# A change to a kernel

A Trainium2 kernel in raw Bass. Each change is traced through the code before it is run; then its result is given, and at the end why.

## The inputs

From the reference program:

~~~python
kernel_name = 'mk_dlrm_tower_d1_rec_r8_f5af3c'
~~~

The reference program's inputs, by name, type and shape:

~~~text
dense_ctx: float32 [2048, 16]
ids: int32 [2048, 27]
tbl_0: float32 [1000, 128]
tbl_1: float32 [1250, 128]
tbl_2: float32 [1000, 128]
tbl_3: float32 [1000, 128]
tbl_4: float32 [1250, 128]
tbl_5: float32 [1250, 128]
tbl_6: float32 [125000, 128]
tbl_7: float32 [12500, 128]
tbl_8: float32 [1250, 128]
tbl_9: float32 [12500, 128]
tbl_10: float32 [1250, 128]
tbl_11: float32 [1250, 128]
tbl_12: float32 [1250, 128]
tbl_13: float32 [1250, 128]
tbl_14: float32 [1250, 128]
tbl_15: float32 [12500, 128]
tbl_16: float32 [1000, 128]
tbl_17: float32 [12500, 128]
tbl_18: float32 [1000, 128]
tbl_19: float32 [12500, 128]
tbl_20: float32 [1000, 128]
tbl_21: float32 [1250, 128]
tbl_22: float32 [12500, 128]
tbl_23: float32 [1000, 128]
tbl_24: float32 [1000, 128]
tbl_25: float32 [1000, 128]
tbl_26: float32 [1000, 128]
W_top1: float32 [367, 512]
b_top1: float32 [512]
W_top2: float32 [512, 256]
b_top2: float32 [256]
W_top3: float32 [256, 1]
~~~

## The kernel

This version passes the check below. Parts that the changes do not touch are left out, as marked.

~~~python
from contextlib import ExitStack
import numpy as np
import concourse.bass as bass
from concourse import mybir
F32 = mybir.dt.float32
F32R = mybir.dt.float32r
I32 = mybir.dt.int32
ALU = mybir.AluOpType
ACT = mybir.ActivationFunctionType
P = 128
B, NF, D, CTX = 2048, 27, 128, 16
H1, H2 = 512, 256
TILES = 2
PAIRS = B // (TILES * P)
W = TILES * P
SIZES = [1000, 1250, 1000, 1000, 1250, 1250, 125000, 12500, 1250, 12500, 1250, 1250, 1250, 1250,
         1250, 12500, 1000, 12500, 1000, 12500, 1000, 1250, 12500, 1000, 1000, 1000, 1000]
MM_ROWS, CH = 1000, 8
MP = MM_ROWS // CH
NM = 10
MM_TABLES = [f for f in range(NF) if SIZES[f] == MM_ROWS][:NM]
XR, XCH, XHALVES = 1250, 10, 2
XH = XCH // XHALVES
X = SIZES.index(XR)
IDS_TABLES = MM_TABLES + [X]
GATHERED = [f for f in range(NF) if f not in IDS_TABLES]
NG = len(GATHERED)
SLOTS = GATHERED + IDS_TABLES
PARTS = 2
OH = 4
EMB_STAGES = 6
NE = NM + XHALVES
ACT_ONEHOTS = (3, 6)
LOOK_TABLES = 2
LOOK = NM // LOOK_TABLES
TR = [range(0, 4), range(4, 8), range(8, 12), range(12, 16)]
NT = len(TR)
BUILT = NM - len(ACT_ONEHOTS)
XJOB = LOOK
JOBS = LOOK + 1 + TILES * NT
EMB_BANKS = 4
BANK = [k % EMB_BANKS for k in range(JOBS)]
BY_DVE = (LOOK + 1) * [0] + TILES * [0, 1, 0, 1]
DVE_JOBS = sum(BY_DVE)
ACT_JOBS = JOBS - DVE_JOBS
IDS = [range(0, 2), range(2, OH), range(OH, NM + 1)]
CALLS_AFTER = [{3: 6}, {3: 8}]
def ids_part(k):
    return sum(k >= part.stop for part in IDS)
def row_job(t, k):
    return LOOK + 1 + t * NT + k
NJ = NF - 1
Q, G = 4, 32
SHIFTS, RUN = NF // 2, 9
PAIRS_CH = SHIFTS * RUN
KCH = NF // RUN
CTX_CH = [P - PAIRS_CH, CTX - (P - PAIRS_CH), 0]
K1 = [PAIRS_CH + n for n in CTX_CH]
JEXT = NF + SHIFTS
SLOT = NF
COLS = 32
MLP_JOBS = 6
BANKS = 2
N1, N2 = H1 // P, H2 // P
LAST_LAYERS = [("z", 0), ("h1", 0), ("h2", 0), ("z", 1), ("y", 0), ("h1", 1), ("h2", 1), ("y", 1)]
def first_layer_rows():
    rows = []
    for c in range(KCH):
# ... lines 69 to 75 left out
def dlrm_tower(nc, ids, ids_mm, ident_in, dense_ctx, tables, W1, b1, W2, b2, W3, out):
    with ExitStack() as ctx:
        def sb(name, shape, dt):
            return ctx.enter_context(nc.sbuf_tensor(name, shape, dt))
        def ps(name, shape):
            return ctx.enter_context(nc.psum_tensor(name, shape, F32))
        def sem(name):
            return ctx.enter_context(nc.semaphore(name))
        def sb_view(tile, first, dims, start=0, count=P):
            full = tile[:]
            pitch = full.ap[0][0]
            return bass.AP(full.tensor, start * pitch + first, [[pitch, count], *dims])
        ident = sb("ident", [P, P], F32)
        row_of = sb("row_of", [P, CH + XCH], F32)
        row_of_i = sb("row_of_i", [P, CH + XCH], I32)
        w1_sb = sb("w1_sb", [P, KCH, H1], F32)
        w2_sb = sb("w2_sb", [P, N1, H2], F32)
        w3_sb = sb("w3_sb", [P, N2], F32)
        b1_sb = sb("b1_sb", [P, N1], F32)
        b2_sb = sb("b2_sb", [P, N2], F32)
# ... lines 96 to 100 left out
        ids_b = sb("ids_b", [P, NM + 1, W], I32)
        onehot = sb("onehot", [P, OH, CH, W], F32R)
# ... lines 103 to 105 left out
        zT = sb("zT", [P, KCH, W], F32)
        h1 = sb("h1", [P, N1, W], F32)
        h2 = sb("h2", [P, N2, W], F32)
        y = sb("y", [1, W], F32)
        y_last = sb("y_last", [1, W], F32)
        stage = [sb_view(embT, t * (P * SLOT + COLS - NF) + k * CH * D, [[1, CH * D]])
                 for t in range(TILES) for k in range(EMB_STAGES // TILES)] + [
            turned[:, 0:CH * D], sb_view(h1, 0, [[1, CH * D]]),
            sb_view(w1_sb, 0, [[1, CH * D]]), sb_view(w2_sb, 0, [[1, CH * D]])]
        x_stage = turned[:, 0:XCH * D]
        emb_ps = [ps(f"emb_ps{k}", [P, 512]) for k in range(EMB_BANKS)]
        gram_ps = ps("gram_ps", [P, G * COLS])
        mlp_ps = [ps(f"mlp_ps{k}", [P, 512]) for k in range(2)]
# ... lines 119 to 129 left out
        s_row = sem("s_row")
        s_pad = sem("s_pad")
        s_idx = [sem(f"s_idx{t}") for t in range(TILES)]
        s_ids = [sem(f"s_ids{h}") for h in range(len(IDS))]
        s_ctx = sem("s_ctx")
        s_rows = [[sem(f"s_rows{t}_{k}") for k in range(NT)] for t in range(TILES)]
        pool_waited = sem("pool_waited")
        gathers_written = sem("gathers_written")
        sp_waited = sem("sp_waited")
        s_onehot = sem("s_onehot")
        s_away = sem("s_away")
        onehot_act = sem("onehot_act")
        s_looked = sem("s_looked")
        emb_filled = sem("emb_filled")
        emb_act = sem("emb_act")
        emb_dve = sem("emb_dve")
        gram_filled = sem("gram_filled")
        s_turned = sem("s_turned")
        s_ext = sem("s_ext")
        s_z = sem("s_z")
        mlp_filled = sem("mlp_filled")
        mlp_moved = sem("mlp_moved")
        s_out = sem("s_out")
        def past(eng, s, value):
            if not (isinstance(value, int) and value <= 0):
                eng.wait_ge(s, value)
        def sweep(eng, body):
            body(0, True, False)
            with eng.Fori(1, PAIRS - 1) as p:
                body(p, False, False)
            body(PAIRS - 1, False, True)
        def wait_moved(eng, p, job):
            by_dve = sum(BY_DVE[:job + 1])
            if BY_DVE[job]:
                eng.wait_ge(emb_dve, p * DVE_JOBS + by_dve)
            else:
                eng.wait_ge(emb_act, p * ACT_JOBS + job + 1 - by_dve)
        def looked(p, k):
            if isinstance(p, int) and p == 0:
                return k + 1
            return p * (LOOK + 1) + k
        def slot_free(eng, p, e):
            if e % LOOK_TABLES:
                eng.wait_ge(emb_filled, p * JOBS + e // LOOK_TABLES + 1)
            else:
                eng.wait_ge(s_looked, looked(p, e // LOOK_TABLES))
# ... lines 176 to 187 left out
        def load_in_two(eng, dst, src, landed):
            n = src.shape[0]
            for a, b in ((0, n // 16 * 16), (n // 16 * 16, n)):
                if a < b:
                    eng.dma_start(dst[a:b, :], src[a:b, :]).then_inc(landed, 16)
        block = ctx.enter_context(nc.Block())
        @block.sync
        def _(sp):
            def load_ids(p, h):
                a, b = IDS[h].start, IDS[h].stop
                src = ids_mm[bass.ds(p, 1), a * W:b * W].rearrange("one n -> (one n)")
                sp.dma_start(ids_b[:, a:b, :].rearrange("p f w -> p (f w)"), src.partition_broadcast(P)
                             ).then_inc(s_ids[h], 16)
            def ids_read(p, h):
                if isinstance(p, int) and p == 0:
                    done = IDS[h].stop if h < 2 else NM
                    sp.wait_ge(onehot_act, sum(f < done for f in ACT_ONEHOTS))
                    sp.wait_ge(s_onehot, done - sum(f < done for f in ACT_ONEHOTS))
                else:
                    sp.wait_ge(s_onehot, BUILT + (p - 1) * NE + (IDS[h].stop if h < 2 else NE))
            def load_idx(p, t):
                sp.dma_start(idx[:, t, :], ids[bass.ts(p * TILES + t, P), :]).then_inc(s_idx[t], 16)
            def load_table(k):
                src = tables[MM_TABLES[k]].rearrange("(p c) d -> p (c d)", c=CH)
                load_in_two(sp, stage[k], src, s_stage[k])
            def store_y(p, y):
                sp.dma_start(out[bass.ts(p, W), :].rearrange("n o -> o n"), y[:]).then_inc(s_out, 16)
            sp.sem_inc(s_out, 16)
            load_idx(0, 0)
# ... lines 217 to 242 left out
            def body(p, first, last):
                if not last and not first:
                    for h in range(2):
                        ids_read(p, h)
                        load_ids(p + 1, h)
                if first:
                    sp.wait_ge(s_pad, 1)
                past(sp, mlp_filled, (p - 1) * MLP_JOBS + TILES)
                src = dense_ctx[bass.ts(p, W), :].rearrange("(t p) c -> p t c", p=P)
                for c in range(KCH):
                    if CTX_CH[c]:
                        at = sum(CTX_CH[:c])
                        sp.dma_start(z[:, :, c, PAIRS_CH:PAIRS_CH + CTX_CH[c]], src[:, :, at:at + CTX_CH[c]]
                                     ).then_inc(s_ctx, 16)
                if not last:
                    for t in range(TILES):
                        for k in range(NT):
                            sp.wait_ge(s_rows[t][k], (p + 1) * 16 * len(TR[k]))
                            sp.sem_inc(sp_waited, 1)
                        if first:
                            sp.wait_ge(s_x, 16 * TILES)
                        load_idx(p + 1, t)
                        if t == 0:
                            ids_read(p, 2)
                            load_ids(p + 1, 2)
                if not first:
                    sp.wait_ge(mlp_moved, BANKS + p * MLP_JOBS)
                    store_y(p - 1, y)
            sweep(sp, body)
            sp.wait_ge(mlp_moved, BANKS + (PAIRS - 1) * MLP_JOBS + len(LAST_LAYERS))
            store_y(PAIRS - 1, y_last)
            sp.wait_ge(s_out, (PAIRS + 1) * 16)
        @block.gpsimd
        def _(pool):
            pool.iota(row_of_i[:, 0:CH], [[1, CH]], base=0, channel_multiplier=CH).then_inc(s_rowi, 1)
            pool.iota(row_of_i[:, CH:], [[1, XCH]], base=0, channel_multiplier=XCH).then_inc(s_rowi, 1)
            def one_queued(n):
                past(pool, gathers_written, n - 1)
# ... lines 281 to 303 left out
            def body(p, first, last):
                extra = 0 if first else TILES
                for t in range(TILES):
                    pool.wait_ge(s_idx[t], (p + 1) * 16)
                    for k in range(NT):
                        past(pool, emb_filled, (p - 1) * JOBS + row_job(t, k) + 1)
                        pool.sem_inc(pool_waited, 1)
                        keep_step(p, t, k)
                        for n in TR[k]:
                            f = GATHERED[n]
                            one_queued((p * TILES + t) * NG + n + (TILES if first and t else extra))
                            pool.indirect_dma_start(rows[:, t, n, :], None, tables[f],
                                                    bass.IndirectOffsetOnAxis(idx[:, t, f:f + 1], 0),
                                                    engine_sem=gathers_written
                                                    ).then_inc(s_rows[t][k], 16)
                    if first and t == 0:
                        pool.wait_ge(s_idx[1], 16)
                        for t2 in range(TILES):
                            one_queued(NG + t2)
                            pool.indirect_dma_start(x_rows[:, t2, :], None, tables[X],
                                                    bass.IndirectOffsetOnAxis(idx[:, t2, X:X + 1], 0),
                                                    engine_sem=gathers_written
                                                    ).then_inc(s_x, 16)
            sweep(pool, body)
        @block.scalar
        def _(act):
            def split_high(k):
                act.wait_ge(s_stage[k], 32)
                nc.scalar.activation(parts[0:MP, k, 0, :], stage[k][0:MP, :], ACT.Copy).then_inc(s_high, 1)
            def split_x_high():
                act.wait_ge(s_x_stage, 32)
                nc.scalar.activation(x_parts[0:MP, 0, :], x_stage[0:MP, :], ACT.Copy).then_inc(s_x_high, 1)
            def make_onehot(f):
                act.wait_ge(s_row, 1)
                act.wait_ge(s_ids[ids_part(f)], 16)
                if f >= OH:
                    slot_free(act, 0, f - OH)
                for c in range(CH):
                    nc.scalar.activation(onehot[:, f % OH, c, :], ids_b[:, f, :], ACT.Abs,
                                         bias=row_of[:, c:c + 1], scale=-1.0).then_inc(s_away, 1)
                act.wait_ge(s_away, CH * (ACT_ONEHOTS.index(f) + 1))
                nc.scalar.activation(onehot[:, f % OH], onehot[:, f % OH].bitcast(F32), ACT.Relu,
                                     bias=1.0, scale=-1.0).then_inc(onehot_act, 1)
            def move_lookup(p, k):
                act.wait_ge(emb_filled, p * JOBS + k + 1)
                if isinstance(p, int) and p == 0 and k == 0:
                    act.wait_ge(s_low, EMB_STAGES)
                nc.scalar.activation(*lookup_views(k), ACT.Copy).then_inc(emb_act, 1)
            def move_x(p):
                act.wait_ge(emb_filled, p * JOBS + XJOB + 1)
                nc.scalar.activation(*x_views(), ACT.Copy).then_inc(emb_act, 1)
            def move_rows(p, t, k):
                act.wait_ge(emb_filled, p * JOBS + row_job(t, k) + 1)
                nc.scalar.activation(*row_views(t, k), ACT.Copy).then_inc(emb_act, 1)
            def move_z(p, t):
                act.wait_ge(mlp_filled, p * MLP_JOBS + t + 1)
                nc.scalar.activation(zT[:, :, t * P:(t + 1) * P],
                                     mlp_ps[t][:, 0:KCH * P].rearrange("k (c b) -> k c b", c=KCH),
                                     ACT.Copy).then_inc(mlp_moved, 1)
            def bias_relu(dst, bias, p, job, ns):
                act.wait_ge(mlp_filled, p * MLP_JOBS + job + 1)
                for m, n in enumerate(ns):
                    last = nc.scalar.activation(dst[:, n, :], mlp_ps[job % 2][:, m * W:(m + 1) * W], ACT.Relu,
                                                bias=bias[:, n:n + 1])
                last.then_inc(mlp_moved, 1)
            def move_y(p):
                act.wait_ge(mlp_filled, (p + 1) * MLP_JOBS)
                act.wait_ge(s_out, (p + 1) * 16)
                nc.scalar.activation(y[:], mlp_ps[1][0:1, 0:W], ACT.Copy).then_inc(mlp_moved, 1)
            def last_layers(kind, t):
                job = LAST_LAYERS.index((kind, t))
                act.wait_ge(mlp_filled, (PAIRS - 1) * MLP_JOBS + job + 1)
                src, cols = mlp_ps[job % 2], bass.ts(t, P)
                if kind == "z":
                    done = nc.scalar.activation(zT[:, :, cols], src[:, 0:KCH * P].rearrange("k (c b) -> k c b", c=KCH),
                                                ACT.Copy)
                elif kind == "y":
                    done = nc.scalar.activation(y_last[:, cols], src[0:1, 0:P], ACT.Copy)
                else:
                    dst, bias, count = (h1, b1_sb, N1) if kind == "h1" else (h2, b2_sb, N2)
                    for n in range(count):
                        done = nc.scalar.activation(dst[:, n, cols], src[:, bass.ts(n, P)], ACT.Relu,
                                                    bias=bias[:, n:n + 1])
                done.then_inc(mlp_moved, 1)
            def layers(p, step):
                if step == 0:
                    move_z(p, 1)
                elif step == 1:
                    act.wait_ge(s_const, 16 * 4)
                    bias_relu(h1, b1_sb, p, 2, (0, 1))
                elif step == 2:
                    bias_relu(h1, b1_sb, p, 3, (2, 3))
                elif step == 3:
                    bias_relu(h2, b2_sb, p, 4, (0, 1))
                else:
                    move_y(p)
            act.sem_inc(mlp_moved, BANKS)
            for k in range(NM):
                if k in ACT_ONEHOTS:
                    make_onehot(k)
                split_high(k)
                if k >= NM - 2:
                    move_lookup(0, k - NM + 2)
            def body(p, first, last):
                for k in range(2 if first else 0, LOOK):
                    move_lookup(p, k)
                    if not first and k == 0:
                        layers(p - 1, 0)
                    if not first and k == 2:
                        layers(p - 1, 1)
                move_x(p)
                for t in range(TILES):
                    for k in range(NT):
                        if not BY_DVE[row_job(t, k)]:
                            if last and t and k == NT - 2:
                                layers(p - 1, 3)
                                layers(p - 1, 4)
                                last_layers("z", 0)
                            move_rows(p, t, k)
                    if not first and not (last and t):
                        layers(p - 1, 2 + t)
                    if first and t == 0:
                        split_x_high()
                if not last:
                    if not first:
                        layers(p - 1, 4)
                    move_z(p, 0)
            sweep(act, body)
            for kind, t in LAST_LAYERS[1:]:
                last_layers(kind, t)
        @block.vector
        def _(dve):
            def split_low(k):
                dve.wait_ge(s_stage[k], 32)
                dve.wait_ge(s_high, k + 1)
                nc.vector.tensor_tensor(parts[0:MP, k, 1, :], stage[k][0:MP, :],
                                        parts[0:MP, k, 0, :].bitcast(F32), ALU.subtract).then_inc(s_low, 1)
            def split_x_low():
                dve.wait_ge(s_x_stage, 32)
                dve.wait_ge(s_x_high, 1)
                nc.vector.tensor_tensor(x_parts[0:MP, 1, :], x_stage[0:MP, :],
                                        x_parts[0:MP, 0, :].bitcast(F32), ALU.subtract).then_inc(s_x_low, 1)
            def make_onehot(k):
                dve.wait_ge(s_ids[ids_part(k)], 16)
                if k >= OH:
                    slot_free(dve, 0, k - OH)
                for c in range(CH):
                    last = nc.vector.tensor_scalar(onehot[:, k % OH, c, :], ids_b[:, k, :], row_of[:, c:c + 1], None,
                                                   ALU.is_equal)
                last.then_inc(s_onehot, 1)
            def make_two(p, k):
                dve.wait_ge(s_ids[ids_part(k)], (p + 1) * 16)
                if k >= OH:
                    slot_free(dve, p, k + 1 - OH)
                else:
                    held = NM if isinstance(p, int) and p == 1 else NE
                    slot_free(dve, p - 1, [e for e in range(held) if e % OH == k + 1][-1])
                for c in range(CH):
                    last = nc.vector.tensor_scalar(onehot[:, k % OH:k % OH + LOOK_TABLES, c, :],
                                                   ids_b[:, k:k + LOOK_TABLES, :], row_of[:, c:c + 1], None,
                                                   ALU.is_equal)
                last.then_inc(s_onehot, LOOK_TABLES)
            def make_half(p, h):
                slot_free(dve, p, NM + h - OH)
# ... lines 468 to 472 left out
            def move_rows(p, t, k):
                dve.wait_ge(emb_filled, p * JOBS + row_job(t, k) + 1)
                nc.vector.tensor_copy(*row_views(t, k)).then_inc(emb_dve, 1)
            def flip(p, t):
                dve.wait_ge(gram_filled, p * TILES + t + 1)
                past(dve, s_z, p * TILES + t)
                nc.vector.transpose(turned[:, 0:NJ * G], gram_ps[:].rearrange("p (g j) -> p j g", g=G)[:, 0:NJ, :]
                                    ).then_inc(s_turned, 1)
            def fill_z(p, t):
                dve.wait_ge(s_turned, p * TILES + t + 1)
                nc.vector.tensor_copy(turned[:, NF * 32:], turned[:, 0:SHIFTS * 32]).then_inc(s_ext, 1)
                nc.vector.tensor_copy(sb_view(turned, NJ * 32 + NJ - SHIFTS, [[1, SHIFTS]]),
                                      sb_view(turned, (NJ - SHIFTS) * 32 + NJ, [[32, SHIFTS]])
                                      ).then_inc(s_ext, 1)
                dve.wait_ge(s_ext, (p * TILES + t + 1) * 2)
                src = sb_view(turned, 32, [[33 * RUN, KCH], [32, SHIFTS], [33, RUN]])
                dst = z[:, t, :, 0:PAIRS_CH].rearrange("b c (s r) -> b c s r", r=RUN)
                nc.vector.tensor_copy(dst, src).then_inc(s_z, 1)
            dve.memset(z[:, :, 1:, PAIRS_CH:], 0.0).then_inc(s_pad, 1)
            dve.wait_ge(s_rowi, 2)
            nc.vector.tensor_copy(row_of[:], row_of_i[:]).then_inc(s_row, 1)
            dve.memset(embT[:, :, P * SLOT:], 0.0).then_inc(s_pad, 1)
            dve.wait_ge(s_row, 1)
            make_onehot(0)
            make_onehot(1)
            split_low(0)
            split_low(1)
            make_onehot(2)
            split_low(2)
            split_low(3)
            for k in range(OH, NM):
                if k not in ACT_ONEHOTS:
                    make_onehot(k)
                split_low(k)
            def body(p, first, last):
                if not first:
                    flip(p - 1, 1)
                    fill_z(p - 1, 1)
                    for k in range(OH, NM, LOOK_TABLES):
                        make_two(p, k)
                    for h in range(XHALVES):
                        make_half(p, h)
                if not last and not first:
                    make_two(p + 1, 0)
                for t in range(TILES):
                    for k in range(NT):
                        if BY_DVE[row_job(t, k)]:
                            if last and t and k == 3:
                                fill_z(p, 0)
                            move_rows(p, t, k)
                    if t and not last:
                        fill_z(p, 0)
                    if first and t == 0:
                        split_x_low()
                        dve.wait_ge(s_x_low, 1)
                    if first and t:
                        make_two(p + 1, 0)
                    if not last and not first and t == 0:
                        make_two(p + 1, LOOK_TABLES)
                    if t == 0:
                        flip(p, 0)
                if first:
                    make_two(p + 1, LOOK_TABLES)
            sweep(dve, body)
            flip(PAIRS - 1, 1)
            fill_z(PAIRS - 1, 1)
        @block.tensor
        def _(pe):
            def bank_free(p, job):
                before = [j for j in range(job) if BANK[j] == BANK[job]]
                if before and not before[-1] < row_job(1, 0) <= job:
                    wait_moved(pe, p, before[-1])
            def lookup(p, k):
                bank_free(p, k)
                for m in range(LOOK_TABLES):
                    f = k * LOOK_TABLES + m
                    if isinstance(p, int) and p == 0:
                        pe.wait_ge(s_high, f + 1)
                        if f in ACT_ONEHOTS:
                            pe.wait_ge(onehot_act, ACT_ONEHOTS.index(f) + 1)
                        else:
                            pe.wait_ge(s_onehot, sum(k not in ACT_ONEHOTS for k in range(f + 1)))
                    elif m == 0:
                        pe.wait_ge(s_onehot, BUILT + (p - 1) * NE + f + LOOK_TABLES)
                    for part in range(PARTS):
                        if part and isinstance(p, int) and p == 0:
                            pe.wait_ge(s_low, f + 1)
                        for c in range(CH):
                            last = nc.tensor.matmul(emb_ps[BANK[k]][:, m * W:(m + 1) * W],
# ... lines 562 to 564 left out
                                                    stop=(c == CH - 1 and part == PARTS - 1))
                    last.then_inc(emb_filled if m else s_looked, 1)
            def lookup_x(p):
                bank_free(p, XJOB)
                pe.wait_ge(s_x_low, 1)
                for h in range(XHALVES):
                    pe.wait_ge(s_onehot, BUILT + (p - 1) * NE + NM + h + 1)
                    for part in range(PARTS):
                        for c in range(XH):
                            at = (h * XH + c) * D
# ... lines 575 to 586 left out
            def transpose_rows(p, t, k):
                bank = emb_ps[BANK[row_job(t, k)]]
                bank_free(p, row_job(t, k))
                pe.wait_ge(s_rows[t][k], (p + 1) * 16 * len(TR[k]))
                for m, n in enumerate(TR[k]):
                    done = nc.tensor.transpose(bank[:, m * P:(m + 1) * P], rows[:, t, n, :], ident[:])
                done.then_inc(emb_filled, 1)
            def gram(p, t, gs=range(G)):
                if 0 in gs:
                    emb_moved(p, t)
                    past(pe, s_turned, p * TILES + t)
                for g in gs:
                    for q in range(Q):
                        at = (g * Q + q) * SLOT
                        last = nc.tensor.matmul(gram_ps[q * COLS:(q + 1) * COLS, g * COLS:g * COLS + NJ],
                                                embT[:, t, at:at + COLS], embT[:, t, at:at + NJ],
                                                start=True, stop=True)
                if G - 1 in gs:
                    last.then_inc(gram_filled, 1)
            def transpose_z(p, t):
                pe.wait_ge(s_z, p * TILES + t + 1)
                pe.wait_ge(s_ctx, (p + 1) * 16 * sum(n > 0 for n in CTX_CH))
                pe.wait_ge(mlp_moved, p * MLP_JOBS + t + 1)
                for c in range(KCH):
                    last = nc.tensor.transpose(mlp_ps[t][:, c * P:(c + 1) * P], z[:, t, c, :], ident[:])
                last.then_inc(mlp_filled, 1)
# ... lines 613 to 622 left out
            def first_layer_rest(p, call):
                first_layer(p, 1, call)
            def second_layer(p, call):
# ... lines 626 to 630 left out
                if call == N2 * N1 - 1:
                    done.then_inc(mlp_filled, 1)
            def third_layer(p):
                pe.wait_ge(mlp_moved, BANKS + p * MLP_JOBS + 5)
                for m in range(N2):
                    done = nc.tensor.matmul(mlp_ps[1][0:1, 0:W], w3_sb[:, m:m + 1], h2[:, m, :],
                                            start=(m == 0), stop=(m == N2 - 1))
                done.then_inc(mlp_filled, 1)
            def last_layers(kind, t, ns=range(N1)):
                job, cols = LAST_LAYERS.index((kind, t)), bass.ts(t, P)
                dst = mlp_ps[job % 2]
                source = {"h1": "z", "h2": "h1", "y": "h2"}.get(kind)
                before = max(job - BANKS, LAST_LAYERS.index((source, t)) if source else job - BANKS)
                pe.wait_ge(mlp_moved, BANKS + (PAIRS - 1) * MLP_JOBS + before + 1)
                if kind == "z":
                    pe.wait_ge(s_z, (PAIRS - 1) * TILES + t + 1)
                    if t == 0:
                        pe.wait_ge(s_ctx, PAIRS * 16 * sum(n > 0 for n in CTX_CH))
                    for c in range(KCH):
                        done = nc.tensor.transpose(dst[:, c * P:(c + 1) * P], z[:, t, c, :], ident[:])
                elif kind == "h1":
                    for n in ns:
                        for c in range(KCH):
                            done = nc.tensor.matmul(dst[:, bass.ts(n, P)], w1_sb[0:K1[c], c, n * P:(n + 1) * P],
                                                    zT[0:K1[c], c, cols], start=(c == 0), stop=(c == KCH - 1))
                elif kind == "h2":
                    for m in range(N2):
                        for n in range(N1):
                            done = nc.tensor.matmul(dst[:, bass.ts(m, P)], w2_sb[:, n, m * P:(m + 1) * P],
                                                    h1[:, n, cols], start=(n == 0), stop=(n == N1 - 1))
                else:
                    for m in range(N2):
                        done = nc.tensor.matmul(dst[0:1, 0:P], w3_sb[:, m:m + 1], h2[:, m, cols],
                                                start=(m == 0), stop=(m == N2 - 1))
                if kind != "h1" or N1 - 1 in ns:
                    done.then_inc(mlp_filled, 1)
            def emb_moved(p, t):
                done = [row_job(t, k) for k in range(NT)]
                wait_moved(pe, p, max(j for j in done if BY_DVE[j]))
                wait_moved(pe, p, max(j for j in done if not BY_DVE[j]))
            def lookups(p, first, last):
                for k in range(LOOK):
                    lookup(p, k)
                    if not first and k == 0:
                        transpose_z(p - 1, 1)
                    if not first and k == 2:
                        pe.wait_ge(s_w1, 16 * sum(1 + (n % 16 > 0) for n in K1))
                        pe.wait_ge(s_const, 16 * 4)
                        for call in range(2 * KCH):
                            first_layer(p - 1, 0, call)
                if first:
                    transpose_x()
                else:
                    lookup_x(p)
            def last_rows(p):
                transpose_rows(p, 1, 0)
                for call in range(N2 * N1):
                    second_layer(p - 1, call)
                transpose_rows(p, 1, 1)
                third_layer(p - 1)
                last_layers("z", 0)
                transpose_rows(p, 1, 2)
                transpose_rows(p, 1, 3)
                last_layers("h1", 0, range(0, N1 // 2))
                gram(p, 1, range(0, G // 2))
                last_layers("h1", 0, range(N1 // 2, N1))
                gram(p, 1, range(G // 2, G))
                last_layers("h2", 0)
            def body(p, first, last):
                lookups(p, first, last)
                if first:
                    pe.wait_ge(s_ident, 16)
                    pe.wait_ge(s_pad, 2)
                for t in range(TILES):
                    if last and t:
                        last_rows(p)
                    else:
                        calls = 0
                        for k in range(NT):
                            transpose_rows(p, t, k)
                            for _ in range(0 if first else CALLS_AFTER[t].get(k, 0)):
                                (first_layer_rest, second_layer)[t](p - 1, calls)
                                calls += 1
                        gram(p, t)
                if not first and not last:
                    third_layer(p - 1)
                if not last:
                    transpose_z(p, 0)
            sweep(pe, body)
            for kind, t in LAST_LAYERS[3:]:
                last_layers(kind, t)
def kernel(**inputs):
    import concourse.bacc as bacc
    from concourse.bass_utils import run_bass_kernel_spmd
    nc = bacc.Bacc("TRN2", target_bir_lowering=False, num_devices=1)
    arrays = {}
    def give(name, a):
        a = np.ascontiguousarray(a)
        arrays[name] = a
        return nc.dram_tensor(name, a.shape, mybir.dt.from_np(a.dtype), kind="ExternalInput").ap()
# ... lines 731 to 734 left out
    ident = give("in_ident", np.eye(P, dtype=np.float32))
# ... lines 736 to 739 left out
    out = nc.dram_tensor("out", (B, 1), F32, kind="ExternalOutput").ap()
# ... lines 741 to 744 left out
~~~

## The check

Each version is built for the chip and then run in the instruction-level simulator with its race detector on. The run must end, and the outputs must be finite and agree with the reference within bounds. A version can fail by a data race, a semaphore race, a deadlock, NaN or inf, wrong values, a read of memory that it has not written, or a refusal by the build. The simulator fills memory that was never written with NaN and refuses most reads of bytes that still belong to an earlier tile.

## Change 1, to the kernel above

~~~diff
--- before.py
+++ after.py
@@ -30,12 +30,10 @@
 OH = 4
 EMB_STAGES = 6
 NE = NM + XHALVES
-ACT_ONEHOTS = (3, 6)
 LOOK_TABLES = 2
 LOOK = NM // LOOK_TABLES
 TR = [range(0, 4), range(4, 8), range(8, 12), range(12, 16)]
 NT = len(TR)
-BUILT = NM - len(ACT_ONEHOTS)
 XJOB = LOOK
 JOBS = LOOK + 1 + TILES * NT
 EMB_BANKS = 4
@@ -61,8 +59,8 @@
 COLS = 32
 MLP_JOBS = 6
 BANKS = 2
+TAIL_MOVES = 2 * TILES + 1
 N1, N2 = H1 // P, H2 // P
-LAST_LAYERS = [("z", 0), ("h1", 0), ("h2", 0), ("z", 1), ("y", 0), ("h1", 1), ("h2", 1), ("y", 1)]
 def first_layer_rows():
     rows = []
     for c in range(KCH):
@@ -107,7 +105,6 @@
         h1 = sb("h1", [P, N1, W], F32)
         h2 = sb("h2", [P, N2, W], F32)
         y = sb("y", [1, W], F32)
-        y_last = sb("y_last", [1, W], F32)
         stage = [sb_view(embT, t * (P * SLOT + COLS - NF) + k * CH * D, [[1, CH * D]])
                  for t in range(TILES) for k in range(EMB_STAGES // TILES)] + [
             turned[:, 0:CH * D], sb_view(h1, 0, [[1, CH * D]]),
@@ -137,8 +134,6 @@
         gathers_written = sem("gathers_written")
         sp_waited = sem("sp_waited")
         s_onehot = sem("s_onehot")
-        s_away = sem("s_away")
-        onehot_act = sem("onehot_act")
         s_looked = sem("s_looked")
         emb_filled = sem("emb_filled")
         emb_act = sem("emb_act")
@@ -150,6 +145,9 @@
         mlp_filled = sem("mlp_filled")
         mlp_moved = sem("mlp_moved")
         s_out = sem("s_out")
+        tail_filled = sem("tail_filled")
+        tail_act = sem("tail_act")
+        tail_dve = sem("tail_dve")
         def past(eng, s, value):
             if not (isinstance(value, int) and value <= 0):
                 eng.wait_ge(s, value)
@@ -158,6 +156,10 @@
             with eng.Fori(1, PAIRS - 1) as p:
                 body(p, False, False)
             body(PAIRS - 1, False, True)
+        def sweep_alike(eng, body):
+            body(0, True)
+            with eng.Fori(1, PAIRS) as p:
+                body(p, False)
         def wait_moved(eng, p, job):
             by_dve = sum(BY_DVE[:job + 1])
             if BY_DVE[job]:
@@ -200,17 +202,15 @@
                              ).then_inc(s_ids[h], 16)
             def ids_read(p, h):
                 if isinstance(p, int) and p == 0:
-                    done = IDS[h].stop if h < 2 else NM
-                    sp.wait_ge(onehot_act, sum(f < done for f in ACT_ONEHOTS))
-                    sp.wait_ge(s_onehot, done - sum(f < done for f in ACT_ONEHOTS))
+                    sp.wait_ge(s_onehot, IDS[h].stop if h < 2 else NM)
                 else:
-                    sp.wait_ge(s_onehot, BUILT + (p - 1) * NE + (IDS[h].stop if h < 2 else NE))
+                    sp.wait_ge(s_onehot, NM + (p - 1) * NE + (IDS[h].stop if h < 2 else NE))
             def load_idx(p, t):
                 sp.dma_start(idx[:, t, :], ids[bass.ts(p * TILES + t, P), :]).then_inc(s_idx[t], 16)
             def load_table(k):
                 src = tables[MM_TABLES[k]].rearrange("(p c) d -> p (c d)", c=CH)
                 load_in_two(sp, stage[k], src, s_stage[k])
-            def store_y(p, y):
+            def store_y(p):
                 sp.dma_start(out[bass.ts(p, W), :].rearrange("n o -> o n"), y[:]).then_inc(s_out, 16)
             sp.sem_inc(s_out, 16)
             load_idx(0, 0)
@@ -267,10 +267,10 @@
                             load_ids(p + 1, 2)
                 if not first:
                     sp.wait_ge(mlp_moved, BANKS + p * MLP_JOBS)
-                    store_y(p - 1, y)
+                    store_y(p - 1)
             sweep(sp, body)
-            sp.wait_ge(mlp_moved, BANKS + (PAIRS - 1) * MLP_JOBS + len(LAST_LAYERS))
-            store_y(PAIRS - 1, y_last)
+            sp.wait_ge(tail_act, TAIL_MOVES)
+            store_y(PAIRS - 1)
             sp.wait_ge(s_out, (PAIRS + 1) * 16)
         @block.gpsimd
         def _(pool):
@@ -333,17 +333,6 @@
             def split_x_high():
                 act.wait_ge(s_x_stage, 32)
                 nc.scalar.activation(x_parts[0:MP, 0, :], x_stage[0:MP, :], ACT.Copy).then_inc(s_x_high, 1)
-            def make_onehot(f):
-                act.wait_ge(s_row, 1)
-                act.wait_ge(s_ids[ids_part(f)], 16)
-                if f >= OH:
-                    slot_free(act, 0, f - OH)
-                for c in range(CH):
-                    nc.scalar.activation(onehot[:, f % OH, c, :], ids_b[:, f, :], ACT.Abs,
-                                         bias=row_of[:, c:c + 1], scale=-1.0).then_inc(s_away, 1)
-                act.wait_ge(s_away, CH * (ACT_ONEHOTS.index(f) + 1))
-                nc.scalar.activation(onehot[:, f % OH], onehot[:, f % OH].bitcast(F32), ACT.Relu,
-                                     bias=1.0, scale=-1.0).then_inc(onehot_act, 1)
             def move_lookup(p, k):
                 act.wait_ge(emb_filled, p * JOBS + k + 1)
                 if isinstance(p, int) and p == 0 and k == 0:
@@ -370,21 +359,12 @@
                 act.wait_ge(mlp_filled, (p + 1) * MLP_JOBS)
                 act.wait_ge(s_out, (p + 1) * 16)
                 nc.scalar.activation(y[:], mlp_ps[1][0:1, 0:W], ACT.Copy).then_inc(mlp_moved, 1)
-            def last_layers(kind, t):
-                job = LAST_LAYERS.index((kind, t))
-                act.wait_ge(mlp_filled, (PAIRS - 1) * MLP_JOBS + job + 1)
-                src, cols = mlp_ps[job % 2], bass.ts(t, P)
-                if kind == "z":
-                    done = nc.scalar.activation(zT[:, :, cols], src[:, 0:KCH * P].rearrange("k (c b) -> k c b", c=KCH),
-                                                ACT.Copy)
-                elif kind == "y":
-                    done = nc.scalar.activation(y_last[:, cols], src[0:1, 0:P], ACT.Copy)
-                else:
-                    dst, bias, count = (h1, b1_sb, N1) if kind == "h1" else (h2, b2_sb, N2)
-                    for n in range(count):
-                        done = nc.scalar.activation(dst[:, n, cols], src[:, bass.ts(n, P)], ACT.Relu,
-                                                    bias=bias[:, n:n + 1])
-                done.then_inc(mlp_moved, 1)
+            def tail_relu(dst, bias, t, bank, ns, filled):
+                act.wait_ge(tail_filled, filled)
+                for n in ns:
+                    last = nc.scalar.activation(dst[:, n, t * P:(t + 1) * P], emb_ps[bank][:, n * P:(n + 1) * P],
+                                                ACT.Relu, bias=bias[:, n:n + 1])
+                last.then_inc(tail_act, 1)
             def layers(p, step):
                 if step == 0:
                     move_z(p, 1)
@@ -399,12 +379,10 @@
                     move_y(p)
             act.sem_inc(mlp_moved, BANKS)
             for k in range(NM):
-                if k in ACT_ONEHOTS:
-                    make_onehot(k)
                 split_high(k)
                 if k >= NM - 2:
                     move_lookup(0, k - NM + 2)
-            def body(p, first, last):
+            def body(p, first):
                 for k in range(2 if first else 0, LOOK):
                     move_lookup(p, k)
                     if not first and k == 0:
@@ -415,22 +393,23 @@
                 for t in range(TILES):
                     for k in range(NT):
                         if not BY_DVE[row_job(t, k)]:
-                            if last and t and k == NT - 2:
-                                layers(p - 1, 3)
-                                layers(p - 1, 4)
-                                last_layers("z", 0)
                             move_rows(p, t, k)
-                    if not first and not (last and t):
+                    if not first:
                         layers(p - 1, 2 + t)
                     if first and t == 0:
                         split_x_high()
-                if not last:
-                    if not first:
-                        layers(p - 1, 4)
-                    move_z(p, 0)
-            sweep(act, body)
-            for kind, t in LAST_LAYERS[1:]:
-                last_layers(kind, t)
+                if not first:
+                    layers(p - 1, 4)
+                move_z(p, 0)
+            sweep_alike(act, body)
+            tail_relu(h1, b1_sb, 0, 0, (0, 1), 1)
+            move_z(PAIRS - 1, 1)
+            tail_relu(h1, b1_sb, 1, 1, (0, 1), 3)
+            tail_relu(h2, b2_sb, 0, 2, (0,), 5)
+            tail_relu(h2, b2_sb, 1, 3, (0,), 7)
+            act.wait_ge(tail_filled, 9)
+            act.wait_ge(s_out, PAIRS * 16)
+            nc.scalar.activation(y[:], mlp_ps[0][0:1, 0:W], ACT.Copy).then_inc(tail_act, 1)
         @block.vector
         def _(dve):
             def split_low(k):
@@ -443,19 +422,11 @@
                 dve.wait_ge(s_x_high, 1)
                 nc.vector.tensor_tensor(x_parts[0:MP, 1, :], x_stage[0:MP, :],
                                         x_parts[0:MP, 0, :].bitcast(F32), ALU.subtract).then_inc(s_x_low, 1)
-            def make_onehot(k):
-                dve.wait_ge(s_ids[ids_part(k)], 16)
-                if k >= OH:
-                    slot_free(dve, 0, k - OH)
-                for c in range(CH):
-                    last = nc.vector.tensor_scalar(onehot[:, k % OH, c, :], ids_b[:, k, :], row_of[:, c:c + 1], None,
-                                                   ALU.is_equal)
-                last.then_inc(s_onehot, 1)
             def make_two(p, k):
                 dve.wait_ge(s_ids[ids_part(k)], (p + 1) * 16)
                 if k >= OH:
                     slot_free(dve, p, k + 1 - OH)
-                else:
+                elif not (isinstance(p, int) and p == 0):
                     held = NM if isinstance(p, int) and p == 1 else NE
                     slot_free(dve, p - 1, [e for e in range(held) if e % OH == k + 1][-1])
                 for c in range(CH):
@@ -488,22 +459,30 @@
                 src = sb_view(turned, 32, [[33 * RUN, KCH], [32, SHIFTS], [33, RUN]])
                 dst = z[:, t, :, 0:PAIRS_CH].rearrange("b c (s r) -> b c s r", r=RUN)
                 nc.vector.tensor_copy(dst, src).then_inc(s_z, 1)
+            def tail_relu(dst, bias, t, bank, ns, filled):
+                dve.wait_ge(tail_filled, filled)
+                for n in ns:
+                    last = nc.vector.tensor_scalar(dst[:, n, t * P:(t + 1) * P], emb_ps[bank][:, n * P:(n + 1) * P],
+                                                   bias[:, n:n + 1], 0.0, ALU.add, ALU.max)
+                last.then_inc(tail_dve, 1)
             dve.memset(z[:, :, 1:, PAIRS_CH:], 0.0).then_inc(s_pad, 1)
             dve.wait_ge(s_rowi, 2)
             nc.vector.tensor_copy(row_of[:], row_of_i[:]).then_inc(s_row, 1)
             dve.memset(embT[:, :, P * SLOT:], 0.0).then_inc(s_pad, 1)
             dve.wait_ge(s_row, 1)
-            make_onehot(0)
-            make_onehot(1)
+            make_two(0, 0)
             split_low(0)
             split_low(1)
-            make_onehot(2)
+            make_two(0, 2)
             split_low(2)
+            make_two(0, 4)
             split_low(3)
-            for k in range(OH, NM):
-                if k not in ACT_ONEHOTS:
-                    make_onehot(k)
+            make_two(0, 6)
+            for k in range(4, 8):
                 split_low(k)
+            make_two(0, 8)
+            split_low(8)
+            split_low(9)
             def body(p, first, last):
                 if not first:
                     flip(p - 1, 1)
@@ -517,10 +496,8 @@
                 for t in range(TILES):
                     for k in range(NT):
                         if BY_DVE[row_job(t, k)]:
-                            if last and t and k == 3:
-                                fill_z(p, 0)
                             move_rows(p, t, k)
-                    if t and not last:
+                    if t:
                         fill_z(p, 0)
                     if first and t == 0:
                         split_x_low()
@@ -536,6 +513,10 @@
             sweep(dve, body)
             flip(PAIRS - 1, 1)
             fill_z(PAIRS - 1, 1)
+            tail_relu(h1, b1_sb, 0, 0, (2, 3), 2)
+            tail_relu(h1, b1_sb, 1, 1, (2, 3), 4)
+            tail_relu(h2, b2_sb, 0, 2, (1,), 6)
+            tail_relu(h2, b2_sb, 1, 3, (1,), 8)
         @block.tensor
         def _(pe):
             def bank_free(p, job):
@@ -548,12 +529,10 @@
                     f = k * LOOK_TABLES + m
                     if isinstance(p, int) and p == 0:
                         pe.wait_ge(s_high, f + 1)
-                        if f in ACT_ONEHOTS:
-                            pe.wait_ge(onehot_act, ACT_ONEHOTS.index(f) + 1)
-                        else:
-                            pe.wait_ge(s_onehot, sum(k not in ACT_ONEHOTS for k in range(f + 1)))
+                        if m == 0:
+                            pe.wait_ge(s_onehot, f + LOOK_TABLES)
                     elif m == 0:
-                        pe.wait_ge(s_onehot, BUILT + (p - 1) * NE + f + LOOK_TABLES)
+                        pe.wait_ge(s_onehot, NM + (p - 1) * NE + f + LOOK_TABLES)
                     for part in range(PARTS):
                         if part and isinstance(p, int) and p == 0:
                             pe.wait_ge(s_low, f + 1)
@@ -568,7 +547,7 @@
                 bank_free(p, XJOB)
                 pe.wait_ge(s_x_low, 1)
                 for h in range(XHALVES):
-                    pe.wait_ge(s_onehot, BUILT + (p - 1) * NE + NM + h + 1)
+                    pe.wait_ge(s_onehot, NM + (p - 1) * NE + NM + h + 1)
                     for part in range(PARTS):
                         for c in range(XH):
                             at = (h * XH + c) * D
@@ -591,18 +570,16 @@
                 for m, n in enumerate(TR[k]):
                     done = nc.tensor.transpose(bank[:, m * P:(m + 1) * P], rows[:, t, n, :], ident[:])
                 done.then_inc(emb_filled, 1)
-            def gram(p, t, gs=range(G)):
-                if 0 in gs:
-                    emb_moved(p, t)
-                    past(pe, s_turned, p * TILES + t)
-                for g in gs:
+            def gram(p, t):
+                emb_moved(p, t)
+                past(pe, s_turned, p * TILES + t)
+                for g in range(G):
                     for q in range(Q):
                         at = (g * Q + q) * SLOT
                         last = nc.tensor.matmul(gram_ps[q * COLS:(q + 1) * COLS, g * COLS:g * COLS + NJ],
                                                 embT[:, t, at:at + COLS], embT[:, t, at:at + NJ],
                                                 start=True, stop=True)
-                if G - 1 in gs:
-                    last.then_inc(gram_filled, 1)
+                last.then_inc(gram_filled, 1)
             def transpose_z(p, t):
                 pe.wait_ge(s_z, p * TILES + t + 1)
                 pe.wait_ge(s_ctx, (p + 1) * 16 * sum(n > 0 for n in CTX_CH))
@@ -636,39 +613,11 @@
                     done = nc.tensor.matmul(mlp_ps[1][0:1, 0:W], w3_sb[:, m:m + 1], h2[:, m, :],
                                             start=(m == 0), stop=(m == N2 - 1))
                 done.then_inc(mlp_filled, 1)
-            def last_layers(kind, t, ns=range(N1)):
-                job, cols = LAST_LAYERS.index((kind, t)), bass.ts(t, P)
-                dst = mlp_ps[job % 2]
-                source = {"h1": "z", "h2": "h1", "y": "h2"}.get(kind)
-                before = max(job - BANKS, LAST_LAYERS.index((source, t)) if source else job - BANKS)
-                pe.wait_ge(mlp_moved, BANKS + (PAIRS - 1) * MLP_JOBS + before + 1)
-                if kind == "z":
-                    pe.wait_ge(s_z, (PAIRS - 1) * TILES + t + 1)
-                    if t == 0:
-                        pe.wait_ge(s_ctx, PAIRS * 16 * sum(n > 0 for n in CTX_CH))
-                    for c in range(KCH):
-                        done = nc.tensor.transpose(dst[:, c * P:(c + 1) * P], z[:, t, c, :], ident[:])
-                elif kind == "h1":
-                    for n in ns:
-                        for c in range(KCH):
-                            done = nc.tensor.matmul(dst[:, bass.ts(n, P)], w1_sb[0:K1[c], c, n * P:(n + 1) * P],
-                                                    zT[0:K1[c], c, cols], start=(c == 0), stop=(c == KCH - 1))
-                elif kind == "h2":
-                    for m in range(N2):
-                        for n in range(N1):
-                            done = nc.tensor.matmul(dst[:, bass.ts(m, P)], w2_sb[:, n, m * P:(m + 1) * P],
-                                                    h1[:, n, cols], start=(n == 0), stop=(n == N1 - 1))
-                else:
-                    for m in range(N2):
-                        done = nc.tensor.matmul(dst[0:1, 0:P], w3_sb[:, m:m + 1], h2[:, m, cols],
-                                                start=(m == 0), stop=(m == N2 - 1))
-                if kind != "h1" or N1 - 1 in ns:
-                    done.then_inc(mlp_filled, 1)
             def emb_moved(p, t):
                 done = [row_job(t, k) for k in range(NT)]
                 wait_moved(pe, p, max(j for j in done if BY_DVE[j]))
                 wait_moved(pe, p, max(j for j in done if not BY_DVE[j]))
-            def lookups(p, first, last):
+            def lookups(p, first):
                 for k in range(LOOK):
                     lookup(p, k)
                     if not first and k == 0:
@@ -682,43 +631,54 @@
                     transpose_x()
                 else:
                     lookup_x(p)
-            def last_rows(p):
-                transpose_rows(p, 1, 0)
-                for call in range(N2 * N1):
-                    second_layer(p - 1, call)
-                transpose_rows(p, 1, 1)
-                third_layer(p - 1)
-                last_layers("z", 0)
-                transpose_rows(p, 1, 2)
-                transpose_rows(p, 1, 3)
-                last_layers("h1", 0, range(0, N1 // 2))
-                gram(p, 1, range(0, G // 2))
-                last_layers("h1", 0, range(N1 // 2, N1))
-                gram(p, 1, range(G // 2, G))
-                last_layers("h2", 0)
-            def body(p, first, last):
-                lookups(p, first, last)
+            def body(p, first):
+                lookups(p, first)
                 if first:
                     pe.wait_ge(s_ident, 16)
                     pe.wait_ge(s_pad, 2)
                 for t in range(TILES):
-                    if last and t:
-                        last_rows(p)
-                    else:
-                        calls = 0
-                        for k in range(NT):
-                            transpose_rows(p, t, k)
-                            for _ in range(0 if first else CALLS_AFTER[t].get(k, 0)):
-                                (first_layer_rest, second_layer)[t](p - 1, calls)
-                                calls += 1
-                        gram(p, t)
-                if not first and not last:
+                    calls = 0
+                    for k in range(NT):
+                        transpose_rows(p, t, k)
+                        for _ in range(0 if first else CALLS_AFTER[t].get(k, 0)):
+                            (first_layer_rest, second_layer)[t](p - 1, calls)
+                            calls += 1
+                    gram(p, t)
+                if not first:
                     third_layer(p - 1)
-                if not last:
-                    transpose_z(p, 0)
-            sweep(pe, body)
-            for kind, t in LAST_LAYERS[3:]:
-                last_layers(kind, t)
+                transpose_z(p, 0)
+            def tail_first_layer(t):
+                pe.wait_ge(mlp_moved, BANKS + (PAIRS - 1) * MLP_JOBS + t + 1)
+                for n in range(N1):
+                    for c in range(KCH):
+                        done = nc.tensor.matmul(emb_ps[t][:, n * P:(n + 1) * P],
+                                                w1_sb[0:K1[c], c, n * P:(n + 1) * P],
+                                                zT[0:K1[c], c, t * P:(t + 1) * P], start=(c == 0), stop=(c == KCH - 1))
+                    if n % 2:
+                        done.then_inc(tail_filled, 1)
+            def tail_second_layer(t):
+                pe.wait_ge(tail_act, t + 1)
+                pe.wait_ge(tail_dve, t + 1)
+                for m in range(N2):
+                    for n in range(N1):
+                        done = nc.tensor.matmul(emb_ps[TILES + t][:, m * P:(m + 1) * P],
+                                                w2_sb[:, n, m * P:(m + 1) * P], h1[:, n, t * P:(t + 1) * P],
+                                                start=(n == 0), stop=(n == N1 - 1))
+                    done.then_inc(tail_filled, 1)
+            def tail_third_layer():
+                pe.wait_ge(tail_act, 2 * TILES)
+                pe.wait_ge(tail_dve, 2 * TILES)
+                for m in range(N2):
+                    done = nc.tensor.matmul(mlp_ps[0][0:1, 0:W], w3_sb[:, m:m + 1], h2[:, m, :],
+                                            start=(m == 0), stop=(m == N2 - 1))
+                done.then_inc(tail_filled, 1)
+            sweep_alike(pe, body)
+            tail_first_layer(0)
+            transpose_z(PAIRS - 1, 1)
+            tail_first_layer(1)
+            for t in range(TILES):
+                tail_second_layer(t)
+            tail_third_layer()
 def kernel(**inputs):
     import concourse.bacc as bacc
     from concourse.bass_utils import run_bass_kernel_spmd
~~~

### Trace

1. The hunks in order.
 - Constants: `ACT_ONEHOTS`, `BUILT` and `LAST_LAYERS` go; `TAIL_MOVES` = 5 comes.
 - Buffers and semaphores: `y_last`, `s_away` and `onehot_act` go; `tail_filled`, `tail_act`, `tail_dve` and `sweep_alike` come.
 - SP: `ids_read` counts from `NM`; the last store waits on `tail_act` and reads `y`.
 - ACT: no one-hots; a uniform body over pairs 1..7; a tail reading `emb_ps[0..3]` and `mlp_ps`, writing `zT`, h1, h2 and y.
 - DVE: all of pair 0's one-hots through `make_two`; `fill_z` moves to the end of t=1; the tail relus n = 2, 3 of h1 and n = 1 of h2.
 - PE: new one-hot waits; whole `gram`; uniform body; tail layers into `emb_ps[0..3]`, the last one into `mlp_ps[0]`.

2. Does the one-hot prologue deadlock? `make_two(0,0)` and `make_two(0,2)` need no free slot, and s_onehot reaches 4. `make_two(0,4)` calls slot_free with e=1, so emb_filled>=1. Lookup 0 needs s_onehot 2, s_high 2 and s_low 2, and splits 0 and 1 precede it. `make_two(0,6)` has e=3, needing emb_filled>=2 and thus s_low 4; split 3 precedes it. `make_two(0,8)` has e=5, needing emb_filled>=3 and s_low 6; splits 4..7 precede it. Lookup 4 reuses bank 0 and waits emb_act>=1, which `move_lookup(0,0)` supplies at ACT k=8 with its s_low>=6 already met. The prologue ends.

3. Ids and slots. Tables 0,1 lie in part 0, tables 2,3 in part 1 and the rest in part 2, so one ids wait per `make_two` covers both tables. For pair 1, k=0 picks e=9 (emb_filled>=5) and k=2 picks e=7 (emb_filled>=4); both are last uses of those slots. `row_of` is covered by `dve.wait_ge(s_row, 1)`.

4. One-hot counts. Pair 0 gives 10. Pair 1's lookup 0 waits `NM + 0 + 0 + 2` = 12, met by `make_two(1,0)`. Middle pair 4, table 4: 10+36+6 = 52, which is 10 plus three times 12 plus three pairs of tables. Pair 7's half 1: 10+72+12 = 94, the total. SP's pair 0 waits of 2, 4 and 10 match the same counter. The bodies of `make_half` and `lookup_x` are partly left out.

5. Pair 7 with DVE still on `sweep` and PE/ACT on `sweep_alike`. DVE does flip(7,0) after t=0, so s_turned=15, which `gram(7,1)` needs. Its moves of jobs 11 and 13 come before fill_z(7,0), so `emb_moved(7,1)` does not wait on z. s_z=15 then frees `transpose_z(7,0)`. DVE builds nothing for pair 8 and PE asks for none.

6. mlp counts. After pairs 0..6, mlp_moved is 2+42 = 44; `move_z(7,0)` makes 45, and `tail_first_layer(0)` waits 2+42+1 = 45. `transpose_z(7,1)` waits 44, the y move of pair 6, which frees `mlp_ps[1]`. It raises mlp_filled to 44, which `move_z(7,1)` waits for; that gives 46, the wait of `tail_first_layer(1)`.

7. Tail counts. The first layers raise tail_filled to 1,2 and 3,4; the second layers to 5,6 and 7,8; the third to 9. ACT waits 1,3,5,7,9 and DVE 2,4,6,8. tail_act ends at 5 = `TAIL_MOVES`; tail_dve ends at 4. Second layer t waits t+1 on both; the third waits 4 and 4. ACT's `move_z(7,1)` needs `flip` and `fill_z(7,1)`, which DVE does before its tail. No cycle appears.

8. Are `emb_ps[0..3]` free at the tail's start? Jobs 10..13 use banks 2,3,0,1. `gram(7,1)` waits for job 13 on DVE and 12 on ACT, and the earlier move of each engine precedes those, so all four are evacuated. `mlp_ps[0]` was freed by mlp_moved 45.

9. SBUF hazards. h1 and h2 were last read by PE in pair 6, before any tail_filled increment; the Trainium skill says matmuls complete in program order. `zT` column halves are disjoint. The DVE reads `b1_sb` with no direct s_const wait, but PE passed `s_const` 64 before tail_filled rose. `y` is rewritten after s_out>=128, which is the initial 16 plus seven stores, so store 6 has landed. The last store makes 144. The DVE add then max with 0 equals the biased relu, with a [P,1] SBUF scalar and one PSUM tensor input, which is legal.

10. Do two engines share a PSUM bank in the tail? In `tail_first_layer(0)`, `if n % 2: done.then_inc(tail_filled, 1)` raises the count to 1 after n=1. ACT's `tail_relu(h1, b1_sb, 0, 0, (0, 1), 1)` then reads `emb_ps[0][:, 0:256]`. PE goes straight on to n=2 and n=3, writing `emb_ps[0][:, 256:512]`. A [P,512] fp32 tensor is 2 KiB, exactly one bank. No wait stands between n=1 and n=2, so the read and the writes are unordered, on all four quadrants.

11. The bytes are disjoint, so is that enough? The Trainium skill's PSUM page says not: a TensorE write with a ScalarE or VectorE access in one bank and quadrant raises PSUM_COLLISION, even at disjoint columns, and readers mostly get wrong data. DVE waits 2 and may read columns 256:512 while ACT still reads 0:256; the page counts read against read too. Banks 1, 2 and 3 repeat the pattern: tail_filled 5 releases ACT on `emb_ps[2]` while m=1 is being written there.

12. Could accumulation bits also break? Each n group is finished before the next start in that bank, so clearing bits harms no open group. Values are right by byte order alone.

13. Forecast. Step 10 is the only fault found: PE writes and ACT reads meet in `emb_ps[0]` as soon as tail_filled reaches 1, with nothing ordering them. Counts, slots and SBUF hazards close. The doubt is whether the race detector judges by bank or only by overlapping bytes; by bytes the version would pass, with the new write of `y` and the emb banks closed by s_out>=128 and `emb_moved`. A bank conflict counts as a race, so a data race is the likelier result, by a narrow margin.

Verdict before the run: it fails with a data race (chance of passing: 45 in 100).

### Result

The version failed with a data race.

~~~text
PsumBankConflict: PSUM bank conflict (core 0): Activation READ(emb_ps0) and the earlier PE WRITE(emb_ps0) both use PSUM bank 0, partitions 0-31, and nothing orders them: the earlier instruction is PE instruction #3937 and engine Activation is only synchronized with PE instructions through #3931.
Prior Instruction I-2563 :  PE Matmult out=[dt.float32@emb_ps0_set+384:[[512, 128], [1, 128]]] in=[dt.float32@zT_set+512:[[768, 117], [1, 128]], dt.float32@w1_sb_set+1408:[[1536, 117], [1, 128]]] start_tensor_calc=False stop_tensor_calc=True tile_size=(128, 128) tile_position=(0, 0)  update:S[tail_filled]++1
Current Instruction I-1061 : ACT Activation wait:S[tail_filled]>=1 out=[dt.float32@h1_set:[[1024, 128], [1, 128]]] in=[dt.float32@emb_ps0_set:[[512, 128], [1, 128]], dt.float32@b1_sb_set:[[4, 128], [1, 1]], 1, 0] func=ActivationFunctionType.Relu 
~~~

## Trying a fix

Steps 10 and 11 found this. `tail_filled` >= 1 covers PE only through #3931; #3937, writing `emb_ps0_set+384`, is the last `n` = 3 matmul, unordered with the Activation read. Each reader needs its own bank, also in `h2` and between Activation and DVE reads.

~~~diff
--- before.py
+++ after.py
@@ -363,5 +363,5 @@
                 act.wait_ge(tail_filled, filled)
                 for n in ns:
-                    last = nc.scalar.activation(dst[:, n, t * P:(t + 1) * P], emb_ps[bank][:, n * P:(n + 1) * P],
+                    last = nc.scalar.activation(dst[:, n, t * P:(t + 1) * P], emb_ps[bank][:, bass.ts(n % 2, P)],
                                                 ACT.Relu, bias=bias[:, n:n + 1])
                 last.then_inc(tail_act, 1)
@@ -405,7 +405,7 @@
             tail_relu(h1, b1_sb, 0, 0, (0, 1), 1)
             move_z(PAIRS - 1, 1)
-            tail_relu(h1, b1_sb, 1, 1, (0, 1), 3)
-            tail_relu(h2, b2_sb, 0, 2, (0,), 5)
-            tail_relu(h2, b2_sb, 1, 3, (0,), 7)
+            tail_relu(h1, b1_sb, 1, 2, (0, 1), 3)
+            tail_relu(h2, b2_sb, 0, 0, (0,), 5)
+            tail_relu(h2, b2_sb, 1, 2, (0,), 7)
             act.wait_ge(tail_filled, 9)
             act.wait_ge(s_out, PAIRS * 16)
@@ -463,5 +463,5 @@
                 dve.wait_ge(tail_filled, filled)
                 for n in ns:
-                    last = nc.vector.tensor_scalar(dst[:, n, t * P:(t + 1) * P], emb_ps[bank][:, n * P:(n + 1) * P],
+                    last = nc.vector.tensor_scalar(dst[:, n, t * P:(t + 1) * P], emb_ps[bank][:, bass.ts(n % 2, P)],
                                                    bias[:, n:n + 1], 0.0, ALU.add, ALU.max)
                 last.then_inc(tail_dve, 1)
@@ -514,7 +514,7 @@
             flip(PAIRS - 1, 1)
             fill_z(PAIRS - 1, 1)
-            tail_relu(h1, b1_sb, 0, 0, (2, 3), 2)
-            tail_relu(h1, b1_sb, 1, 1, (2, 3), 4)
-            tail_relu(h2, b2_sb, 0, 2, (1,), 6)
+            tail_relu(h1, b1_sb, 0, 1, (2, 3), 2)
+            tail_relu(h1, b1_sb, 1, 3, (2, 3), 4)
+            tail_relu(h2, b2_sb, 0, 1, (1,), 6)
             tail_relu(h2, b2_sb, 1, 3, (1,), 8)
         @block.tensor
@@ -652,5 +652,5 @@
                 for n in range(N1):
                     for c in range(KCH):
-                        done = nc.tensor.matmul(emb_ps[t][:, n * P:(n + 1) * P],
+                        done = nc.tensor.matmul(emb_ps[TILES * t + n // 2][:, bass.ts(n % 2, P)],
                                                 w1_sb[0:K1[c], c, n * P:(n + 1) * P],
                                                 zT[0:K1[c], c, t * P:(t + 1) * P], start=(c == 0), stop=(c == KCH - 1))
@@ -662,5 +662,5 @@
                 for m in range(N2):
                     for n in range(N1):
-                        done = nc.tensor.matmul(emb_ps[TILES + t][:, m * P:(m + 1) * P],
+                        done = nc.tensor.matmul(emb_ps[TILES * t + m][:, m * P:(m + 1) * P],
                                                 w2_sb[:, n, m * P:(m + 1) * P], h1[:, n, t * P:(t + 1) * P],
                                                 start=(n == 0), stop=(n == N1 - 1))
~~~

Tile t now fills bank 2t for Activation and bank 2t+1 for DVE, so PE moves to another bank before each reader is released. The second layer reuses the pair only after `tail_act` and `tail_dve` reach t+1, which cover both reads. Columns match: `n % 2` for h1, and 0 and 1 for h2. No count changes. The new risk is a wrong bank pairing; a hidden fault elsewhere in the change remains possible, but the other counts close. Chance of passing: 88 in 100.

The patched version passed the check.

The run confirms that, with the bank pairs and the `n % 2` columns, nothing unordered is left for the checker and the outputs agree; the version was not run on a chip. The patch cures the fault. It adds no wait, changes no count and gives up no part of the change: the second layer shares the first layer's banks behind waits that already stood. More exactly than in the try, the last matmul into a bank carries the increment that releases its reader, so no write to that bank is left unordered with the read. Own banks are one cure; waits that order the accesses to a shared bank would also do. No run tested the h1 and h2 hunks apart.

## Why change 1 failed

The deciding rule is bank and quadrant, not bytes; it comes from the Trainium skill's PSUM page, and the checker applies it. Before the change, `last_layers` signalled once per job, after its last write to the bank, and ACT was the one reader. A chip would be harmed if the accesses overlap in time: wrong data for readers. This kernel on a chip: not run.

The trace in hindsight. The forecast was right. Step 10 decided it, and step 11 supplies the rule.

Step 2's phrase "with its s_low>=6 already met" holds when PE reaches lookup 4, since lookup 3 has waited for `s_low` 8, but need not hold when ACT reaches its own wait. There the preceding `emb_filled` wait of 1 guarantees only `s_low` 2, so ACT may still wait; DVE's splits 2 to 5 supply the rest, and no deadlock follows.

The result settles step 13's doubt: the checker judges by bank, since columns 0 to 127 and 384 to 511 are disjoint. Step 11's further conflicts, ACT against DVE reads in one bank and the early release at 5, were not reported by the run, which stopped at the first. They are absent from the patched version, where each bank has one reader at a time. Step 4 notes its reliance on partly omitted `make_half` and `lookup_x`.

To carry over. When a change splits one PSUM bank's columns among readers or signals part of it early, check that each read is ordered against every write by another engine to that bank in the same 32-partition quadrants, and against every other engine's read there; disjoint columns do not help, while different banks or different quadrants do.
